# A change to a kernel

A Trainium2 kernel in raw Bass. Each change is traced through the code before it is run; then its result is given, and at the end why.

## The inputs

From the reference program:

~~~python
kernel_name = 'mk_conv_preact_d2_conv_nchw16_0fffe8'
_drawn_inputs = setup_inputs
def setup_inputs(seed: int = 0):
    np.random.seed(seed)
    _w = jnp.asarray
    def _rec_inputs():
        import jax
        import jax.numpy as jnp
        _gk = jax.random.key(seed)
        x = -0.000125 + 0.9999 * jax.random.normal(jax.random.fold_in(_gk, 1), (32, 16, 256, 256), jnp.float32)
        return x
    x = _rec_inputs()
    def _L0_conv_setup():
        import jax, jax.numpy as jnp
        from jax import lax
        import numpy as np
        ACTBIT = 8
        B, CIN, COUT, H, W, K = (32, 16, 16, 256, 256, 3)
        key = jax.random.key(seed)
        k1, k2, k3, k4 = jax.random.split(key, 4)
        x = jax.random.normal(k1, (B, CIN, H, W), dtype=jnp.float32)
        weight_int8 = jnp.round(jnp.clip(jax.random.normal(k2, (COUT, CIN, K, K)) * 40.0, -127.0, 127.0)).astype(jnp.float32)
        delta = jax.random.randint(k3, (COUT,), -8, -4).astype(jnp.float32)
        scale_weight = jnp.exp2(delta).astype(jnp.float32)
        bias = jax.random.normal(k4, (COUT,), dtype=jnp.float32)
        return {'x': x, 'weight_int8': weight_int8, 'scale_weight': scale_weight, 'bias': bias}
    _L0_conv_all = _L0_conv_setup()
    _L0_conv_in = {k: v for k, v in _L0_conv_all.items() if k in ('weight_int8', 'scale_weight', 'bias', )}
    del _L0_conv_all
    def _L1_conv_setup():
        import jax, jax.numpy as jnp
        import numpy as np
        from jax import lax
        K = 3
        P = 1
        _CONV_PAD = K - 1 - P
        def _rconv(a, w):
            return lax.conv_general_dilated(a, w, window_strides=(1, 1), padding=[(_CONV_PAD, _CONV_PAD), (_CONV_PAD, _CONV_PAD)], dimension_numbers=('NCHW', 'OIHW', 'NCHW'))
        key = jax.random.key(seed)
        k1, k2, k3, k4, k5 = jax.random.split(key, 5)
        N, C_IN, C_OUT, H, W = (8, 16, 16, 512, 512)
        x = jax.random.normal(k1, (N, C_IN, H, W), dtype=jnp.float32)
        scale = 1.0 / np.sqrt(C_IN * K * K)
        w_real = jax.random.normal(k2, (C_IN, C_OUT, K, K), dtype=jnp.float32) * scale
        w_imag = jax.random.normal(k3, (C_IN, C_OUT, K, K), dtype=jnp.float32) * scale
        b_real = jax.random.normal(k4, (C_OUT,), dtype=jnp.float32) * scale
        b_imag = jax.random.normal(k5, (C_OUT,), dtype=jnp.float32) * scale
        return {'x': x, 'w_real': w_real, 'w_imag': w_imag, 'b_real': b_real, 'b_imag': b_imag}
    _L1_conv_all = _L1_conv_setup()
    _L1_conv_in = {k: v for k, v in _L1_conv_all.items() if k in ('w_real', 'w_imag', 'b_real', 'b_imag', )}
    del _L1_conv_all
    return {
        "x": x,
        "L0_conv_weight_int8": _L0_conv_in["weight_int8"],
        "L0_conv_scale_weight": _L0_conv_in["scale_weight"],
        "L0_conv_bias": _L0_conv_in["bias"],
        "L1_conv_w_real": _L1_conv_in["w_real"],
        "L1_conv_w_imag": _L1_conv_in["w_imag"],
        "L1_conv_b_real": _L1_conv_in["b_real"],
        "L1_conv_b_imag": _L1_conv_in["b_imag"],
    }
def setup_inputs(seed=0):
    import zlib
    import numpy as np
    out = dict(_drawn_inputs(seed))
    spreads = {}
    factors = {}
    for name, (base, spread) in spreads.items():
        noise = np.random.default_rng([zlib.crc32(name.encode()), seed]).standard_normal(out[name].shape)
        drawn = base * np.exp(spread * noise) if base else spread * noise
        out[name] = jnp.asarray(drawn.astype(out[name].dtype))
    for name, factor in factors.items():
        out[name] = (out[name] * factor).astype(out[name].dtype)
    return out
~~~

## The kernel

This version passes the check below. Parts that the changes do not touch are left out, as marked.

~~~python
from contextlib import ExitStack
import numpy as np
import concourse.bass as bass
from concourse import mybir
B, C, N = 32, 16, 256
F = N // 2
R = 8
HB = N // R
QU = 4
QB = HB // QU
PAIRS = HB // 2
QP = PAIRS // QU
P = R * C
G = 4
HW = N + 2
EPS = 1e-5
MAGIC = 1.5 * 2.0 ** 23
LEVELS = 128.0
CLIP = 127.0
XSCALE = 1.0 / 64
WSCALE = 16.0
ISCALE = 64.0
FIN = XSCALE * WSCALE * ISCALE
XL = F + 4
RUN = 4 * XL
LEAD = 4
PEEL = 1
TURN = 7
STORES = 4
NQ = 8
CONV_OF = [[j] if j < 4 else [2 * j - 4, 2 * j - 3] if j < 10 else [] for j in range(PAIRS)]
BOUND = 5
STATS_AT = 10
IMAGE_AT = 12
AHEAD = 10
TERMS = [(0, 0, 0), (0, 0, 2), (1, 0, 1), (0, 1, 1), (1, 1, 0), (1, 1, 2)]
TABLES = ("dft", "dft_back", "channel", "ident", "inv", "row_mean", "spread", "first_row", "pulse", "group", "mask", "wave_k", "coef_m", "coef_i")
def halves(m):
    hi = m.astype(np.float16)
    return hi, (m - hi.astype(np.float64)).astype(np.float16)
def parts_of(f):
    pr, pi = f.real, f.imag
    return {(0, 0): (pr, -pi), (0, 1): (-pi, -pr), (1, 0): (pi, pr), (1, 1): (pr, -pi)}
def shape_tables():
# ... lines 45 to 75 left out
    tab["first_row"] = np.tile(np.kron(eye, np.arange(R) == 0), (2, 1))
    pulse = np.stack([np.fft.irfft(v * np.ones(F + 1), N) for v in (1, 1j)])
    near, far = pulse[:, :F], pulse[:, :F - 1:-1]
    tab["pulse"] = np.tile(FIN / 2 * np.concatenate([near + far, near - far], 1), (2 * C, 1, 1))
# ... lines 80 to 123 left out
class Tally:
    def __init__(self, engine, sem, base=0):
        self.engine, self.sem, self.base, self.n = engine, sem, base, 0
    def link(self, instruction):
        instruction.then_inc(self.sem, 1)
        self.n += 1
        self.engine.wait_ge(self.sem, self.base + self.n)
def build(nc, x, weight_int8, scale_weight, bias0, w_real, w_imag, b_real, b_imag, out, samples=B):
    fp32, bf16, f16 = mybir.dt.float32, mybir.dt.bfloat16, mybir.dt.float16
    ALU, ACT, AX = mybir.AluOpType, mybir.ActivationFunctionType, mybir.AxisListType
# ... lines 134 to 136 left out
    with ctx:
        def sb(name, shape, dt=fp32):
            return ctx.enter_context(nc.sbuf_tensor(name, shape, dt))
        def pb(name, shape):
            return ctx.enter_context(nc.psum_tensor(name, shape, fp32))
        def sem(name):
            return ctx.enter_context(nc.semaphore(name))
        img = [sb(f"img{i}", [P, HB, N]) for i in range(2)]
        quant = sb("quant", [P, HB, HW], bf16)
        halo = sb("halo", [96, HB, HW], bf16)
# ... lines 147 to 152 left out
        channel = sb("channel", [P, 48])
        zeros = sb("zeros", [P, 96])
        spread = sb("spread", [P, 2 * QB, P], f16)
        first_row = sb("first_row", [2 * C, P], f16)
        impulse = sb("impulse", [2 * C, N], f16)
        group = sb("group", [P, 2, P])
        mask = sb("mask", [P, 78])
        conv0_w = sb("conv0_w", [P, 4, P], bf16)
        image_w = sb("image_w", [48, 2, 4, 2, 2, 48], f16)
        a0 = sb("a0", [P, B])
        b0 = sb("b0", [P, B])
        cst = sb("cst", [P, 8])
        scaled = sb("scaled", [P, 2, N])
        eo = sb("eo", [P, 2, 2, 2, F])
        xt = sb("xt", [P, 2, 2, 2, P])
        xn = sb("xn", [P, 2, 2 * RUN + 4], f16)
        stack = sb("stack", [P, 2, G, RUN], f16)
        y_hi = sb("y_hi", [P, 2, 4, 32, G], f16)
        y_lo = sb("y_lo", [P, 2, 4, 32, G], f16)
        bn = sb("bn", [P, PAIRS, 6])
        row_t = sb("row_t", [P, 2, 48])
        row_n = sb("row_n", [48, 2, 2, XL], f16)
        iy_hi = sb("iy_hi", [P, 2, 3, 3 * C], f16)
        iy_lo = sb("iy_lo", [P, 2, 3, 3 * C], f16)
        im_f = sb("im_f", [P, N])
        images = sb("images", [P, 2, N], f16)
        small = sb("small", [P, 20])
        norm_t = sb("norm", [P, 2, 5])
        norm = [norm_t[:, i] for i in range(2)]
        part_stat, mean_e = small[:, 0:2], small[:, 2:4]
        g_mean, g_var, z_tmp = (small[:, i:i + 2] for i in (4, 6, 8))
        diff = small[:, 10:11]
        bias2, expo, out_scale, image_b = cst[:, 0:2], cst[:, 2:3], cst[:, 3:4], cst[:, 4:5]
        def flat(t):
            names = " ".join("abcdefg"[:len(t.shape) - 1])
            return t.rearrange(f"p {names} -> p ({names})")
# ... lines 189 to 216 left out
        y_ps = [pb(f"y_ps{i}", [P, G, 2, 64]) for i in range(2)]
        fin_ps = pb("fin_ps", [P, 2, 2, F])
        mean_b = pb("mean_b", [P, 512])
        misc_ps = pb("misc_ps", [P, 512])
# ... lines 221 to 224 left out
        stat_ps = misc_ps[:, 452:456]
        load_s = [[sem(f"load{i}{q}") for q in range(QU)] for i in range(2)]
        pair_s = [[sem(f"pair{i}_{j}") for j in range(PAIRS)] for i in range(2)]
        halo_s = [sem(f"halo_s{q}") for q in range(QU)]
        stack_s = [sem(f"stack{b}") for b in range(2)]
        store_s = [sem(f"store{b}") for b in range(STORES)]
        table_s, weight_s, pads_s = sem("table_s"), sem("weight_s"), sem("pads_s")
        p1_dve, p1_act, first_s, setup_p, weights_1 = (sem(n) for n in ("p1_dve", "p1_act", "first_s", "setup_p", "weights_1"))
        gstat_s, gpe_s, gpow_s, gmax_s, gall_s, scale_s = (sem(n) for n in (
            "gstat_s", "gpe_s", "gpow_s", "gmax_s", "gall_s", "scale_s"))
        setup_c = sem("setup_c")
        scaled_s, rounded_s, quant_s = sem("scaled_s"), sem("rounded_s"), sem("quant_s")
        conv_s, x1_s, bn_s = sem("conv_s"), sem("x1_s"), sem("bn_s")
        mean_s, meanc_s = sem("mean_s"), sem("meanc_s")
        bound_c, meane_s, gmean_s, e_s, gvar_s, veps_s, pow_s, zb_s = (sem(n) for n in (
            "bound_c", "meane_s", "gmean_s", "e_s", "gvar_s", "veps_s", "pow_s", "zb_s"))
        rowx_s, rowxh_s, rowxl_s, iy_s, iyh_s, iyl_s, imps_s, imf_s, images_s = (sem(n) for n in (
            "rowx_s", "rowxh_s", "rowxl_s", "iy_s", "iyh_s", "iyl_s", "imps_s", "imf_s",
            "images_s"))
        fold_s, t1_s, t1e_s, dft_s, xhi_s, xlo_s, mix_s, yhi_s, ylo_s, fin_s, even_s, done_s = (sem(n) for n in (
            "fold_s", "t1_s", "t1e_s", "dft_s", "xhi_s", "xlo_s", "mix_s", "yhi_s", "ylo_s", "fin_s", "even_s", "done_s"))
        shift_s = sem("shift_s")
        tick_s = sem("tick_s")
        block = ctx.enter_context(nc.Block())
        def quant_of(j):
            return (1, j + AHEAD) if j < PAIRS - AHEAD else (2, j - PAIRS + AHEAD)
        def periods(engine, period):
            period(-1, 1, False, True, True)
            rounds = (SP2 - 1 - PEEL) // TURN
            for v in range(PEEL):
                for u in range(2):
                    period(v, u, True, True, True)
            if rounds:
                with engine.Fori(0, rounds) as j:
                    for v in range(TURN):
                        for u in range(2):
                            period(TURN * j + v + PEEL, u, True, True, True)
            for v in range(PEEL + rounds * TURN, SP2 - 1):
                for u in range(2):
                    period(v, u, True, True, True)
            period(SP2 - 1, 0, True, True, False)
            period(SP2 - 1, 1, True, False, False)
        def runs(mix, conv, t):
            return mix if t < PAIRS else conv
        def later(s, mix):
            return mix and not (isinstance(s, int) and s == 0)
        def done(s, t):
            return PAIRS * s + t + 1 + LEAD
        def stored(s, t):
            return 32 * (PAIRS // STORES * s + t // STORES + 1) + 1
        def loaded(i):
            return 16 * (SP2 - 1 + NQ) if isinstance(i, int) and i == SP2 - 1 else 16 * (i + 1)
        def wait_stacked(engine, s, t):
            count = 64 * (PAIRS // 2 * s + t // 2 + 1)
            if not (isinstance(count, int) and count <= 0):
                engine.wait_ge(stack_s[t % 2], count)
        def natural(t, part):
            return xn[:, t % 2, 0:2 * RUN].rearrange("p (m l x) -> p m l x", m=4, l=2)[:, :, part, 2:2 + F]
        def in_order(y, t):
            return y[:, t % 2].rearrange("p m x g -> p (m x) g")
        y_by_group = [y[:].rearrange("p g b x -> p (b x) g") for y in y_ps]
        @block.sync
        def _(sp):
            def load(k, u, q):
                src = x[k].rearrange("c (h r) w -> c r h w", r=R)
                for r in range(QB):
                    sp.dma_start(img[u][:, QB * q + r, :], src[:, :, QB * q + r, :]).then_inc(load_s[u][q], 16)
            def load_pair(k, u, j):
                src = x[k].rearrange("c (h r) w -> c r h w", r=R)
                for hb in (2 * j, 2 * j + 1):
                    sp.dma_start(img[u][:, hb, :], src[:, :, hb, :]).then_inc(pair_s[u][j], 16)
            def load_runs(k, u, q):
                src = x[k].rearrange("c (r h) w -> (c r) h w", r=R)
                sp.dma_start(img[u][:, QB * q:QB * q + QB, :], src[:, QB * q:QB * q + QB, :]).then_inc(load_s[u][q], 16)
            for u in range(2):
                for q in range(QU):
# ... lines 301 to 344 left out
            def halo_rows(k, c):
                sp.wait_ge(quant_s, PAIRS * k + QP * (c + 1))
                sp.sem_inc(tick_s, 1)
                sp.wait_ge(conv_s, PAIRS * k + QP * min(c + 2, QU))
                sp.sem_inc(tick_s, 1)
                lo, hi = QB * c, QB * c + QB
                for side, rows, f, l, to in ((0, slice(R - 1, P, R), lo, min(hi, HB - 1), lo + 1),
                                             (1, slice(0, P - R + 1, R), max(lo, 1), hi, max(lo, 1) - 1)):
                    run = (l - f) * HW - 2
                    src = quant_f[rows, f * HW:f * HW + run]
                    src = bass.AP(src.tensor, src.offset, [list(src.ap[0]), [1, 3], [1, run]])
                    sp.dma_start(halo_f[48 * side:48 * side + 48, to * HW:to * HW + run], src).then_inc(halo_s[c], 16)
            def restack(s, t):
                sp.wait_ge(mix_s, done(s, t - 2))
                sp.sem_inc(tick_s, 1)
                sp.wait_ge(xlo_s, done(s, t))
                sp.sem_inc(tick_s, 1)
                for shift in range(2):
                    for part in range(2):
                        first = RUN * part + 2 * shift + 1 - part
                        sp.dma_start(stack[2 * shift + part:P:4, t % 2],
                                     xn[:, t % 2, first:first + RUN]).then_inc(stack_s[t % 2], 16)
            def period(i, u, mix, conv, ahead):
                s = 2 * i + u
                for t in range(PAIRS):
                    if mix and t >= 3 and ahead:
                        sp.wait_ge(store_s[(t - 3) % STORES], stored(s, t - 3))
                        sp.sem_inc(tick_s, 1)
                        load_pair(s + 2, u, t - 3)
                    if later(s, mix) and t < 3 and conv:
                        sp.wait_ge(store_s[(t - 3) % STORES], stored(s - 1, t + PAIRS - 3))
                        sp.sem_inc(tick_s, 1)
                        load_pair(s + 1, 1 - u, t + PAIRS - 3)
                    if runs(mix, conv, t + 3):
                        restack(s, t + 3)
                    if t in (2, 6) and conv:
                        halo_rows(s + 1, t // 4 + 2)
                    if t in (10, 14) and ahead:
                        halo_rows(s + 2, t // 4 - 2)
            for u in range(2):
                for q in range(QU):
                    sp.wait_ge(p1_dve, (samples - 2 + u) * QU + q + 1)
                    sp.sem_inc(tick_s, 1)
                    sp.wait_ge(p1_act, (samples + u) * QU + q + 1)
                    sp.sem_inc(tick_s, 1)
            for b in range(STORES):
                sp.sem_inc(store_s[b], 1)
            for u in range(2):
                for j in range(PAIRS):
                    sp.sem_inc(pair_s[u][j], 1)
            for c in range(2):
                halo_rows(0, c)
            periods(sp, period)
            for b in range(STORES):
                sp.wait_ge(store_s[b], 32 * PAIRS // STORES * samples + 1)
        @block.scalar
        def _(act):
            act.sem_inc(p1_act, 8)
            for q in (t1e_s, xhi_s, yhi_s):
                act.sem_inc(q, LEAD)
            act.sem_inc(meanc_s, 1)
            act.wait_ge(pads_s, 1)
            junk = [quant[:, QB * a:QB * a + QB, 1:N + 1] for a in range(4)]
            def image_sums(i, u, k):
                n = 2 * i + u
                first = neg_first[:, bass.ds(k, 1)]
                for q in range(QU):
                    act.wait_ge(load_s[u][q], loaded(i))
                    act.wait_ge(p1_act, QU * n + q + 7)
                    act.sem_inc(tick_s, 1)
                    if q == 0:
                        nc.scalar.activation(first, img[u][:, 0, 0:1], ACT.Copy, scale=-1.0).then_inc(first_s, 1)
                        act.wait_ge(first_s, n + 1)
                        act.sem_inc(tick_s, 1)
                    rows = img[u][:, QB * q:QB * q + QB, :]
                    nc.scalar.activation(junk[q % 2], rows, ACT.Identity, bias=first,
                                         accum_out=p1[:, 0, bass.ds(k, 1), q])
                    nc.scalar.activation(junk[2 + q % 2], rows, ACT.Square, bias=first,
                                         accum_out=p1[:, 1, bass.ds(k, 1), q]).then_inc(p1_act, 1)
            with act.Fori(0, SP2 - 1) as i:
                for u in range(2):
                    image_sums(i, u, 2 * i + u + 2)
            for u in range(2):
                image_sums(SP2 - 1, u, u)
            def scale_pair(i, u, j):
                k = 2 * i + u
                if not (isinstance(i, int) and i == 0):
                    act.wait_ge(pair_s[u][j], 32 * i + 1)
                act.wait_ge(rounded_s, PAIRS * k + j)
                act.sem_inc(tick_s, 1)
                nc.scalar.activation(scaled[:], img[u][:, 2 * j:2 * j + 2, :], ACT.Identity,
                                     bias=b0[:, bass.ds(k, 1)], scale=a0[:, bass.ds(k, 1)]).then_inc(scaled_s, 1)
            def turn_out(s, t):
                act.wait_ge(t1_s, done(s, t))
                act.wait_ge(dft_s, done(s, t - 2))
                nc.scalar.activation(xt[:, t % 2], t1_ps[:], ACT.Copy).then_inc(t1e_s, 1)
            def x_high(s, u, t):
                v = (u + t // PAIRS) % 2
                act.wait_ge(dft_s, done(s, t))
                wait_stacked(act, s, t - 2)
                nc.scalar.activation(natural(t, 0), x_ps[:].rearrange("p q b k -> p (q b) k"), ACT.Identity,
                                     scale=norm[v][:, 4:5]).then_inc(xhi_s, 1)
            def y_high(s, t):
                act.wait_ge(mix_s, done(s, t))
                act.wait_ge(fin_s, done(s, t - 2))
                nc.scalar.activation(in_order(y_hi, t), y_by_group[t % 2], ACT.Copy).then_inc(yhi_s, 1)
            def store(s, u, t):
                act.wait_ge(done_s, done(s, t))
                act.sem_inc(tick_s, 1)
                dst = out[s].rearrange("c (h r) w -> c r h w", r=R)
                for hb in (2 * t, 2 * t + 1):
                    act.dma_start(dst[:, :, hb, :], img[u][:, hb, :]).then_inc(store_s[t % STORES], 16)
            def period(i, u, mix, conv, ahead):
                s = 2 * i + u
                for t in range(PAIRS):
                    if runs(mix, conv, t + 4):
                        turn_out(s, t + 4)
                    if conv and t == IMAGE_AT + 3:
                        act.wait_ge(iy_s, s + 2)
                        nc.scalar.activation(iy_hi[:], iy_ps[:, :, None, :].to_broadcast([P, 2, 3, 48]),
                                             ACT.Copy).then_inc(iyh_s, 1)
                    if runs(mix, conv, t + 3):
                        x_high(s, u, t + 3)
                    if conv if t < PAIRS - AHEAD else ahead:
                        d, jq = quant_of(t)
                        scale_pair(i + (u + d) // 2, (u + d) % 2, jq)
                    if runs(mix, conv, t + 1):
                        y_high(s, t + 1)
                    if conv and t == IMAGE_AT:
                        act.wait_ge(mean_s, s + 2)
                        nc.scalar.activation(row_t[:, 0, :], mean_ps[0], ACT.Copy)
                        nc.scalar.activation(row_t[:, 1, :], mean_ps[1], ACT.Copy).then_inc(meanc_s, 1)
                    if conv and t == IMAGE_AT + 1:
                        act.wait_ge(rowx_s, s + 2)
                        nc.scalar.activation(row_n[:, :, 0, 2:2 + F], row_x_ps, ACT.Identity,
                                             scale=norm[1 - u][0:48, 3:4]).then_inc(rowxh_s, 1)
                    if conv and t == IMAGE_AT + 3:
                        act.wait_ge(imps_s, s + 2)
                        nc.scalar.activation(im_f[:, 0:F], image_ps[:, 0, :], ACT.Identity, bias=image_b)
                        nc.scalar.activation(im_f[:, F:N], image_ps[:, 1, :], ACT.Copy).then_inc(imf_s, 1)
                    if mix and t >= 2:
                        store(s, u, t - 2)
                    if later(s, mix) and t < 2:
                        store(s - 1, 1 - u, t + PAIRS - 2)
            act.wait_ge(scale_s, 1)
            for j in range(AHEAD):
                scale_pair(0, 0, j)
            periods(act, period)
            for t in (PAIRS - 2, PAIRS - 1):
                store(samples - 1, 1, t)
        @block.gpsimd
        def _(pool):
            pool.sem_inc(fold_s, LEAD)
            setup = Tally(pool, setup_p)
            for tile in (cst[:], quant[:, :, 0:1], quant[:, :, N + 1:N + 2], stack_f[:, 288:576], stack_f[:, 720:864],
                         halo[:, 0, :], halo[:, HB - 1, :]):
                setup.link(nc.gpsimd.memset(tile, 0.0))
            setup.link(nc.gpsimd.memset(expo, -0.5))
            pool.sem_inc(pads_s, 1)
            for tile in (image_f, zeros[:], row_n[:], conv0_w[:]):
                setup.link(nc.gpsimd.memset(tile, 0.0))
            pool.wait_ge(table_s, 16 * len(TABLES))
            pool.wait_ge(weight_s, 16 * (8 + R + 6 + 2 + 3 + 2 + 4))
            setup.link(nc.gpsimd.tensor_scalar(image_b, image_b, FIN, None, ALU.mult))
            for t in range(2):
                nc.gpsimd.tensor_tensor(taps_d[:, t, 0], raw[:, t, :, 0, :], raw[:, t, :, 2, :], ALU.add)
                setup.link(nc.gpsimd.tensor_tensor(taps_d[:, t, 1], raw[:, t, :, 2, :], raw[:, t, :, 0, :], ALU.subtract))
            for m in range(3):
                started = set()
                for i, (f, t, b) in enumerate(TERMS):
                    acc = factors[:, m, 32 * f + 16 * t:32 * f + 16 * t + 16]
                    for part in range(2):
                        taps = (raw[:, part, :, 1, 2 - b], taps_d[:, part, 0, :, 2 - b], taps_d[:, part, 1, :, 2 - b])[m]
                        one = coef_m[:, m // 2, i, part:part + 1]
                        if (f, t) in started:
                            setup.link(nc.gpsimd.tensor_scalar(term, taps, one, None, ALU.mult))
                            setup.link(nc.gpsimd.tensor_tensor(acc, acc, term, ALU.add))
                        else:
                            setup.link(nc.gpsimd.tensor_scalar(acc, taps, one, None, ALU.mult))
                        started.add((f, t))
            for t in range(2):
                for q in range(2):
# ... lines 527 to 567 left out
            def factor(m):
                return factors[:, m, None, :].to_broadcast([P, G, 64])
            base = setup.n
            pool.sem_inc(weights_1, 1)
            with pool.Fori(0, HB) as hb:
# ... lines 573 to 576 left out
                def link(instruction):
                    step[0] += 1
                    instruction.then_inc(setup_p, 1)
                    pool.wait_ge(setup_p, base + 8 * hb + step[0])
                    pool.sem_inc(tick_s, 1)
                pool.wait_ge(weights_1, hb + 1)
                pool.sem_inc(tick_s, 1)
                link(nc.gpsimd.tensor_tensor(t0, factor(1), waves[0], ALU.mult))
                link(nc.gpsimd.tensor_tensor(t1, factor(2), waves[1], ALU.mult))
                link(nc.gpsimd.tensor_tensor(t0, t0, t1, ALU.add))
                link(nc.gpsimd.tensor_tensor(t0, t0, factor(0), ALU.add))
                for rr in range(2):
                    link(nc.gpsimd.tensor_scalar(spaced[:, :, :, rr], t0.rearrange("p g (a o) -> p (g a) o", o=C),
                                                 mask[:, rr:rr + 1], None, ALU.mult))
                link(nc.gpsimd.tensor_copy(at[0], whole))
                link(nc.gpsimd.tensor_tensor(at[1], whole, at[0], ALU.subtract))
                pool.sem_inc(weights_1, 1)
            pool.wait_ge(gpow_s, 1)
            nc.gpsimd.tensor_tensor(p1_u[:, 0:samples], p1_v[:, 0:samples], expo.to_broadcast([P, samples]), ALU.pow).then_inc(gpow_s, 1)
            pool.wait_ge(gmax_s, 1)
            nc.gpsimd.partition_all_reduce(gmax, p1_max, P, bass.bass_isa.ReduceOp.max).then_inc(gall_s, 1)
            def fold(s, u, t):
                v, at = (u + t // PAIRS) % 2, t % PAIRS
                rows = img[v][:, 2 * at:2 * at + 2, :]
                pool.wait_ge(zb_s, s + 1 + t // PAIRS)
                pool.wait_ge(t1_s, done(s, t - 2))
                pool.sem_inc(tick_s, 1)
                even, odd = eo[:, t % 2, :, 0, :], eo[:, t % 2, :, 1, :]
                nc.gpsimd.tensor_scalar(even, rows[:, :, 0:F], norm[v][:, 2:3], None, ALU.add).then_inc(shift_s, 1)
                nc.gpsimd.tensor_tensor(odd, rows[:, :, 0:F], rows[:, :, N - 1:F - 1:-1], ALU.subtract)
                pool.wait_ge(shift_s, done(s, t) - LEAD)
                nc.gpsimd.tensor_tensor(even, even, rows[:, :, N - 1:F - 1:-1], ALU.add).then_inc(fold_s, 1)
            def period(i, u, mix, conv, ahead):
                s = 2 * i + u
                for t in range(PAIRS):
                    if runs(mix, conv, t + 4):
                        fold(s, u, t + 4)
                    if conv and t == STATS_AT + 1:
                        pool.wait_ge(veps_s, s + 2)
                        nc.gpsimd.tensor_tensor(norm[1 - u][:, 0:2], g_var, expo.to_broadcast([P, 2]),
                                                ALU.pow).then_inc(pow_s, 1)
            periods(pool, period)
        @block.vector
        def _(dve):
            for q in (xlo_s, ylo_s, done_s, x1_s):
                dve.sem_inc(q, LEAD)
            setup = Tally(dve, setup_c)
            def image_bounds(i, u, k):
                for q in range(QU):
                    dve.wait_ge(load_s[u][q], loaded(i))
                    rows = img[u][:, QB * q:QB * q + QB, :]
                    nc.vector.tensor_reduce(p1[:, 2, bass.ds(k, 1), q], rows, AX.XY, ALU.max)
                    nc.vector.tensor_reduce(p1[:, 3, bass.ds(k, 1), q], rows, AX.XY,
                                            ALU.min).then_inc(p1_dve, 1)
            with dve.Fori(0, SP2 - 1) as i:
                for u in range(2):
                    image_bounds(i, u, 2 * i + u + 2)
            for u in range(2):
                image_bounds(SP2 - 1, u, u)
            dve.wait_ge(p1_dve, samples * QU)
            dve.wait_ge(p1_act, 8 + samples * QU)
            dve.wait_ge(table_s, 16 * len(TABLES))
            S_ = slice(0, samples)
            cnt = float(HB * N)
            setup.link(nc.vector.tensor_reduce(p1_t[:, S_], p1[:, 0, S_, :], AX.X, ALU.add))
            setup.link(nc.vector.tensor_scalar(p1_t[:, S_], p1_t[:, S_], 1.0 / cnt, None, ALU.mult))
            setup.link(nc.vector.tensor_reduce(p1_v[:, S_], p1[:, 1, S_, :], AX.X, ALU.add))
            setup.link(nc.vector.tensor_tensor(p1_u[:, S_], p1_t[:, S_], p1_t[:, S_], ALU.mult))
            setup.link(nc.vector.scalar_tensor_tensor(p1_v[:, S_], p1_v[:, S_], 1.0 / cnt, p1_u[:, S_],
                                                      ALU.mult, ALU.subtract))
            nc.vector.tensor_tensor(p1_m[:, S_], p1_t[:, S_], neg_first[:, S_], ALU.subtract).then_inc(gstat_s, 1)
            dve.wait_ge(gstat_s, 1)
            dve.wait_ge(gpe_s, 1)
            setup.link(nc.vector.tensor_copy(p1_w[:, S_], misc_ps[:, 0:samples]))
            setup.link(nc.vector.tensor_tensor(p1_t[:, S_], p1_m[:, S_], p1_w[:, S_], ALU.subtract))
            setup.link(nc.vector.tensor_tensor(p1_t[:, S_], p1_t[:, S_], p1_t[:, S_], ALU.mult))
            nc.vector.tensor_tensor(p1_m[:, S_], p1_t[:, S_], p1_v[:, S_], ALU.add).then_inc(gstat_s, 1)
            dve.wait_ge(gpe_s, 2)
            nc.vector.tensor_scalar(p1_v[:, S_], misc_ps[:, 32:32 + samples], EPS, None, ALU.add).then_inc(gpow_s, 1)
            dve.wait_ge(gpow_s, 2)
            setup.link(nc.vector.tensor_reduce(p1_t[:, S_], p1[:, 2, S_, :], AX.X, ALU.max))
# ... lines 658 to 671 left out
            def round_pair(k, j, first=False):
                c = j // QP
                if not first:
                    dve.wait_ge(conv_s, PAIRS * k + QP * (c + 1))
                    dve.wait_ge(halo_s[c], 32 * k)
                dve.wait_ge(scaled_s, PAIRS * k + j + 1)
                rows = quant[:, 2 * j:2 * j + 2, 1:N + 1]
                nc.vector.tensor_scalar(rows, scaled[:], MAGIC, MAGIC, ALU.add, ALU.subtract).then_inc(rounded_s, 1)
                dve.wait_ge(rounded_s, PAIRS * k + j + 1)
                nc.vector.tensor_scalar(rows, rows, CLIP, -CLIP, ALU.min, ALU.max).then_inc(quant_s, 1)
            def x_low(s, u, t):
                v = (u + t // PAIRS) % 2
                dve.wait_ge(xhi_s, done(s, t))
                nc.vector.scalar_tensor_tensor(natural(t, 1), x_ps[:].rearrange("p q b k -> p (q b) k"), norm[v][:, 4:5],
                                               natural(t, 0), ALU.mult, ALU.subtract).then_inc(xlo_s, 1)
            def y_low(s, t):
                dve.wait_ge(yhi_s, done(s, t))
                nc.vector.tensor_tensor(in_order(y_lo, t), y_by_group[t % 2], in_order(y_hi, t), ALU.subtract).then_inc(ylo_s, 1)
            def layer0_pair(k, u, c):
                m = PAIRS * k + c
                rows = img[u][:, 2 * c:2 * c + 2, :]
                dve.wait_ge(conv_s, m + 1 + PAIRS)
                nc.vector.scalar_tensor_tensor(rows, conv_ps[:], out_scale, rows, ALU.mult, ALU.add).then_inc(x1_s, 1)
                dve.wait_ge(x1_s, done(k, c))
                nc.vector.bn_stats(bn[:, c, :], rows).then_inc(bn_s, 1)
            def finish_pair(s, u, t):
                rows = img[u][:, 2 * t:2 * t + 2, :]
                near, far = rows[:, :, 0:F], rows[:, :, N - 1:F - 1:-1]
                even, odd = fin_ps[:, :, 0, :], fin_ps[:, :, 1, :]
                dve.wait_ge(fin_s, done(s, t))
                nc.vector.scalar_tensor_tensor(near, even, 1.0 / FIN, near, ALU.mult, ALU.add).then_inc(even_s, 1)
                nc.vector.scalar_tensor_tensor(far, even, 1.0 / FIN, far, ALU.mult, ALU.add).then_inc(even_s, 1)
                dve.wait_ge(even_s, 2 * (PAIRS * s + t) + 1)
                nc.vector.scalar_tensor_tensor(near, odd, 1.0 / FIN, near, ALU.mult, ALU.add)
                dve.wait_ge(even_s, 2 * (PAIRS * s + t) + 2)
                nc.vector.scalar_tensor_tensor(far, odd, -1.0 / FIN, far, ALU.mult, ALU.add).then_inc(done_s, 1)
            def stats_mean(k):
                dve.wait_ge(bn_s, PAIRS * (k + 1))
                dve.sem_inc(tick_s, 1)
                nc.vector.bn_aggr(part_stat, bn[:].rearrange("p a b -> p (a b)")).then_inc(bound_c, 1)
                dve.wait_ge(bound_c, BOUND * k + 1)
                nc.vector.tensor_tensor(mean_e[:, 0:1], part_stat[:, 0:1], bias2[:, 0:1], ALU.add).then_inc(meane_s, 1)
            def stats_var(k):
                ch = Tally(dve, bound_c, BOUND * k + 1)
                dve.wait_ge(meane_s, k + 1)
                dve.wait_ge(gmean_s, k + 1)
                ch.link(nc.vector.tensor_copy(g_mean, stat_ps[:, 0:2]))
                ch.link(nc.vector.tensor_tensor(diff, mean_e[:, 0:1], g_mean[:, 0:1], ALU.subtract))
                nc.vector.scalar_tensor_tensor(mean_e[:, 1:2], diff, diff, part_stat[:, 1:2],
                                               ALU.mult, ALU.add).then_inc(e_s, 1)
                ch.link(nc.vector.tensor_tensor(z_tmp, bias2, g_mean, ALU.subtract))
                dve.wait_ge(gvar_s, k + 1)
                nc.vector.tensor_scalar(g_var, stat_ps[:, 2:4], EPS, None, ALU.add).then_inc(veps_s, 1)
            def stats_out(k, u):
                dve.wait_ge(pow_s, k + 1)
                nc.vector.tensor_scalar(norm[u][:, 4:5], norm[u][:, 0:1], XSCALE, None, ALU.mult)
                nc.vector.tensor_scalar(norm[u][:, 3:4], norm[u][:, 1:2], XSCALE, None, ALU.mult)
                nc.vector.tensor_scalar(norm[u][:, 2:3], z_tmp[:, 0:1], 2.0, None, ALU.mult).then_inc(zb_s, 1)
                dve.wait_ge(zb_s, k + 1)
            def row_low(k, u):
                dve.wait_ge(rowxh_s, k + 1)
                nc.vector.scalar_tensor_tensor(row_n[:, :, 1, 2:2 + F], row_x_ps, norm[u][0:48, 3:4], row_n[:, :, 0, 2:2 + F],
                                               ALU.mult, ALU.subtract).then_inc(rowxl_s, 1)
            def iy_low(k):
                dve.wait_ge(iyh_s, k + 1)
                nc.vector.tensor_tensor(iy_lo[:], iy_ps[:, :, None, :].to_broadcast([P, 2, 3, 48]), iy_hi[:],
                                        ALU.subtract).then_inc(iyl_s, 1)
            def images_first(k):
                dve.wait_ge(imf_s, k + 1)
                nc.vector.tensor_copy(images[:, 0, :], im_f[:]).then_inc(bound_c, 1)
                dve.wait_ge(bound_c, BOUND * k + BOUND)
                nc.vector.scalar_tensor_tensor(images[:, 0, :], images[:, 0, :], mask[:, 76:77], im_f[:], ALU.mult,
                                               ALU.add).then_inc(images_s, 1)
            def images_second(k):
                dve.wait_ge(images_s, 2 * k + 1)
                nc.vector.tensor_scalar(images[:, 1, :], images[:, 0, :], mask[:, 3:4], None, ALU.mult).then_inc(images_s, 1)
            def period(i, u, mix, conv, ahead):
                s = 2 * i + u
                for t in range(PAIRS):
                    pairs = CONV_OF[t] if conv else []
                    if mix:
                        y_low(s, t)
                    if mix and t == 0:
                        images_second(s)
                    if conv and t == STATS_AT:
                        stats_mean(s + 1)
                    if conv and t == STATS_AT + 1:
                        stats_out(s + 1, 1 - u)
                    if conv and t == IMAGE_AT + 2:
                        row_low(s + 1, 1 - u)
                    if runs(mix, conv, t + 3):
                        x_low(s, u, t + 3)
                    if conv and t == IMAGE_AT + 3:
                        iy_low(s + 1)
                    if pairs:
                        layer0_pair(s + 1, 1 - u, pairs[0])
                    if conv and t == STATS_AT:
                        stats_var(s + 1)
                    if conv if t < PAIRS - AHEAD else ahead:
                        d, jq = quant_of(t)
                        round_pair(s + d, jq, not mix and d == 1)
                    for c in pairs[1:]:
                        layer0_pair(s + 1, 1 - u, c)
                    if mix:
                        finish_pair(s, u, t)
                    if conv and t == IMAGE_AT + 3:
                        images_first(s + 1)
# ... lines 779 to 783 left out
        def _(pe):
            for q in (t1_s, dft_s, mix_s, fin_s):
                pe.sem_inc(q, LEAD)
            pe.sem_inc(conv_s, PAIRS)
            pe.wait_ge(table_s, 16 * len(TABLES))
            pe.wait_ge(gstat_s, 1)
            nc.tensor.matmul(misc_ps[:, 0:samples], group[:, 0, :], p1_m[:, 0:samples], start=True,
                             stop=True).then_inc(gpe_s, 1)
            pe.wait_ge(gstat_s, 2)
            nc.tensor.matmul(misc_ps[:, 32:32 + samples], group[:, 0, :], p1_m[:, 0:samples], start=True,
                             stop=True).then_inc(gpe_s, 1)
            def turn_pair(s, t):
                pe.wait_ge(fold_s, done(s, t))
                pe.wait_ge(t1e_s, done(s, t - 1))
                for b in range(2):
                    for e in range(2):
                        last = nc.tensor.transpose(t1_ps[:, b, e, :], eo[:, t % 2, b, e, :], ident[:])
                last.then_inc(t1_s, 1)
            def dft_pair(s, t):
                pe.wait_ge(t1e_s, done(s, t))
                pe.wait_ge(xlo_s, done(s, t - 1))
                for b in range(2):
                    for q in range(2):
                        last = nc.tensor.matmul(x_ps[:, q, b, :], xt[:, t % 2, b, q, :], dft[:, q, :], start=True, stop=True)
                last.then_inc(dft_s, 1)
            def mix_pair(s, t):
                at = t % PAIRS
                wait_stacked(pe, s, t)
                pe.wait_ge(ylo_s, done(s, t - 2))
                seq = [(f, of, part) for of, part in ((0, 0), (0, 1), (1, 0)) for f in range(2)]
                for b in range(2):
                    for g in range(G):
                        for i, (f, of, part) in enumerate(seq):
                            first = XL * (2 * b + of) + f
                            last = nc.tensor.matmul(y_ps[t % 2][:, g, b, :], stack[:, t % 2, g, first:first + F],
                                                    mix_w[:, 2 * at + b, g, f, part, :], start=i == 0, stop=i == 5)
                last.then_inc(mix_s, 1)
            def finish_pair(s, t):
                pe.wait_ge(ylo_s, done(s, t))
                pe.wait_ge(done_s, done(s, t - 1))
                if t == 0 or t == PAIRS // 2:
                    pe.wait_ge(images_s, 2 * s + (1 if t == 0 else 2))
                for b in range(2):
                    hb = 2 * t + b
                    v, at = hb // (2 * QB), hb % (2 * QB)
                    to = fin_ps[:, b].rearrange("p e w -> p (e w)")
                    nc.tensor.matmul(to, spread[:, at, :], images[:, v, :], start=True, stop=False)
                    if hb == 0:
                        nc.tensor.matmul(to, first_row[:], impulse[:], start=False, stop=False)
                    for q in range(2):
                        for y, part in ((y_hi, 0), (y_hi, 1), (y_lo, 0)):
                            last = nc.tensor.matmul(fin_ps[:, b, q, :], y[:, t % 2, 2 * b + q].rearrange("p x g -> p (x g)"), inv[:, q, part, :],
                                                    start=False, stop=q == 1 and y is y_lo)
                last.then_inc(fin_s, 1)
            def conv_pair(k, c):
                q = c // QP
                pe.wait_ge(quant_s, PAIRS * k + QP * (q + 1))
                pe.wait_ge(halo_s[q], 32 * (k + 1))
                if c % QP == QP - 1 and q + 1 < QU:
                    pe.wait_ge(halo_s[q + 1], 32 * (k + 1))
                pe.wait_ge(x1_s, done(k, c - 1))
                for dw in range(3):
                    nc.tensor.matmul(conv_ps[:], conv0_w[:, dw, :], quant[:, 2 * c:2 * c + 2, dw:dw + N],
                                     start=dw == 0, stop=False)
                nc.tensor.matmul(conv_ps[:], conv0_w[0:96, 3, :], halo[:, 2 * c:2 * c + 2, 0:N], start=False,
                                 stop=True).then_inc(conv_s, 1)
            def row_means(k, u, c):
                pe.wait_ge(x1_s, done(k, c))
                if c == 0:
                    pe.wait_ge(meanc_s, k + 1)
                    nc.tensor.matmul(mean_b[:, 0:96], ident[:], zeros[:], start=True, stop=False)
                for hb in (2 * c, 2 * c + 1):
                    for half in range(2):
                        nc.tensor.matmul(mean_ps[half], img[u][:, hb, F * half:F * half + F], row_mean[:, hb, :],
                                         start=False, stop=False)
            def centre_rows(k, u):
                pe.wait_ge(zb_s, k + 1)
                for half in range(2):
                    last = nc.tensor.matmul(mean_ps[half], norm[u][:, 2:3].to_broadcast([P, P]), channel[:],
                                            start=False, stop=half == 1)
                last.then_inc(mean_s, 1)
            def group_stat(k, sem_in, col, sem_out):
                pe.wait_ge(sem_in, k + 1)
                for layout in range(2):
                    at = 2 * col + layout
                    last = nc.tensor.matmul(stat_ps[:, at:at + 1], group[:, layout, :], mean_e[:, col:col + 1],
                                            start=True, stop=True)
                last.then_inc(sem_out, 1)
            def dft_rows(k):
                pe.wait_ge(meanc_s, k + 2)
                for q in range(2):
                    nc.tensor.matmul(row_x_ps[:, q, :], row_t[:, 0, :], dft[:, q, :], start=True, stop=False)
                    last = nc.tensor.matmul(row_x_ps[:, q, :], row_t[:, 1, :], dft_back[:, q, :], start=False, stop=True)
                last.then_inc(rowx_s, 1)
            def mix_rows(k):
                pe.wait_ge(rowxl_s, k + 1)
                for q in range(2):
                    for off in range(4):
                        for i, (of, part) in enumerate(((0, 0), (0, 1), (1, 0))):
                            first = off + 1 - q
                            last = nc.tensor.matmul(iy_ps, row_n[:, q, of, first:first + F],
                                                    image_w[:, q, off, part].rearrange("p t x -> p (t x)"),
                                                    start=q == 0 and off == 0 and i == 0, stop=q == 1 and off == 3 and i == 2)
                last.then_inc(iy_s, 1)
            def finish_rows(k):
                pe.wait_ge(iyl_s, k + 1)
                for q in range(2):
                    for i, (y, part) in enumerate(((iy_hi, 0), (iy_hi, 1), (iy_lo, 0))):
                        last = nc.tensor.matmul(image_ps[:, q, :], y[:, q].rearrange("p d x -> p (d x)")[:, 0:P], inv[:, q, part, :],
                                                start=i == 0, stop=i == 2)
                last.then_inc(imps_s, 1)
            def period(i, u, mix, conv, ahead):
                s = 2 * i + u
                for t in range(PAIRS):
                    pairs = CONV_OF[t] if conv else []
                    if runs(mix, conv, t + 4):
                        turn_pair(s, t + 4)
                    if runs(mix, conv, t + 3):
                        dft_pair(s, t + 3)
                    if conv and t == STATS_AT:
                        row_means(s + 1, 1 - u, PAIRS - 1)
                        group_stat(s + 1, meane_s, 0, gmean_s)
                    if conv and t == IMAGE_AT:
                        centre_rows(s + 1, 1 - u)
                    for c in pairs[:1]:
                        if c:
                            row_means(s + 1, 1 - u, c - 1)
                        conv_pair(s + 1, c)
                    if conv and t == IMAGE_AT + 2:
                        mix_rows(s + 1)
                    if runs(mix, conv, t + 1):
                        mix_pair(s, t + 1)
                    for c in pairs[1:]:
                        row_means(s + 1, 1 - u, c - 1)
                        conv_pair(s + 1, c)
                    if conv and t == STATS_AT:
                        group_stat(s + 1, e_s, 1, gvar_s)
                    if mix:
                        finish_pair(s, t)
                    if conv and t == IMAGE_AT + 3:
                        finish_rows(s + 1)
                    if conv and t == IMAGE_AT + 1:
                        dft_rows(s + 1)
            pe.wait_ge(weights_1, HB + 1)
            periods(pe, period)
_INS = ["x", "L0_conv_weight_int8", "L0_conv_scale_weight", "L0_conv_bias", "L1_conv_w_real",
        "L1_conv_w_imag", "L1_conv_b_real", "L1_conv_b_imag"]
def kernel(**inputs):
# ... lines 932 to 935 left out
    for name in _INS:
        a = np.ascontiguousarray(inputs[name])
        arrays[f"in_{name}"] = a
        args.append(nc.dram_tensor(f"in_{name}", a.shape, mybir.dt.from_np(a.dtype), kind="ExternalInput").ap())
    args.append(nc.dram_tensor("out", (B, C, N, N), mybir.dt.float32, kind="ExternalOutput").ap())
# ... lines 941 to 944 left out
~~~

## The check

Each version is built for the chip and then run in the instruction-level simulator with its race detector on. The run must end, and the outputs must be finite and agree with the reference within bounds. A version can fail by a data race, a semaphore race, a deadlock, NaN or inf, wrong values, a read of memory that it has not written, or a refusal by the build. The simulator fills memory that was never written with NaN and refuses most reads of bytes that still belong to an earlier tile.

## Change 1, to the kernel above

~~~diff
--- before.py
+++ after.py
@@ -165,6 +165,7 @@
         scaled = sb("scaled", [P, 2, N])
         eo = sb("eo", [P, 2, 2, 2, F])
         xt = sb("xt", [P, 2, 2, 2, P])
+        odd_part = sb("odd_part", [P, 2, 2, F])
         xn = sb("xn", [P, 2, 2 * RUN + 4], f16)
         stack = sb("stack", [P, 2, G, RUN], f16)
         y_hi = sb("y_hi", [P, 2, 4, 32, G], f16)
@@ -241,8 +242,8 @@
         rowx_s, rowxh_s, rowxl_s, iy_s, iyh_s, iyl_s, imps_s, imf_s, images_s = (sem(n) for n in (
             "rowx_s", "rowxh_s", "rowxl_s", "iy_s", "iyh_s", "iyl_s", "imps_s", "imf_s",
             "images_s"))
-        fold_s, t1_s, t1e_s, dft_s, xhi_s, xlo_s, mix_s, yhi_s, ylo_s, fin_s, even_s, done_s = (sem(n) for n in (
-            "fold_s", "t1_s", "t1e_s", "dft_s", "xhi_s", "xlo_s", "mix_s", "yhi_s", "ylo_s", "fin_s", "even_s", "done_s"))
+        fold_s, t1_s, t1e_s, dft_s, xhi_s, xlo_s, mix_s, yhi_s, ylo_s, fin_s, even_s, odd_s, done_s = (sem(n) for n in (
+            "fold_s", "t1_s", "t1e_s", "dft_s", "xhi_s", "xlo_s", "mix_s", "yhi_s", "ylo_s", "fin_s", "even_s", "odd_s", "done_s"))
         shift_s = sem("shift_s")
         tick_s = sem("tick_s")
         block = ctx.enter_context(nc.Block())
@@ -400,7 +401,7 @@
         @block.scalar
         def _(act):
             act.sem_inc(p1_act, 8)
-            for q in (t1e_s, xhi_s, yhi_s):
+            for q in (t1e_s, xhi_s, yhi_s, odd_s):
                 act.sem_inc(q, LEAD)
             act.sem_inc(meanc_s, 1)
             act.wait_ge(pads_s, 1)
@@ -448,6 +449,10 @@
                 act.wait_ge(mix_s, done(s, t))
                 act.wait_ge(fin_s, done(s, t - 2))
                 nc.scalar.activation(in_order(y_hi, t), y_by_group[t % 2], ACT.Copy).then_inc(yhi_s, 1)
+            def odd_out(s, t):
+                act.wait_ge(fin_s, done(s, t))
+                act.wait_ge(done_s, done(s, t - 2))
+                nc.scalar.activation(odd_part[:, t % 2], fin_ps[:, :, 1, :], ACT.Copy, scale=1.0 / FIN).then_inc(odd_s, 1)
             def store(s, u, t):
                 act.wait_ge(done_s, done(s, t))
                 act.sem_inc(tick_s, 1)
@@ -482,6 +487,8 @@
                         act.wait_ge(imps_s, s + 2)
                         nc.scalar.activation(im_f[:, 0:F], image_ps[:, 0, :], ACT.Identity, bias=image_b)
                         nc.scalar.activation(im_f[:, F:N], image_ps[:, 1, :], ACT.Copy).then_inc(imf_s, 1)
+                    if mix:
+                        odd_out(s, t)
                     if mix and t >= 2:
                         store(s, u, t - 2)
                     if later(s, mix) and t < 2:
@@ -495,6 +502,7 @@
         @block.gpsimd
         def _(pool):
             pool.sem_inc(fold_s, LEAD)
+            pool.sem_inc(done_s, LEAD)
             setup = Tally(pool, setup_p)
             for tile in (cst[:], quant[:, :, 0:1], quant[:, :, N + 1:N + 2], stack_f[:, 288:576], stack_f[:, 720:864],
                          halo[:, 0, :], halo[:, HB - 1, :]):
@@ -606,19 +614,32 @@
                 nc.gpsimd.tensor_tensor(odd, rows[:, :, 0:F], rows[:, :, N - 1:F - 1:-1], ALU.subtract)
                 pool.wait_ge(shift_s, done(s, t) - LEAD)
                 nc.gpsimd.tensor_tensor(even, even, rows[:, :, N - 1:F - 1:-1], ALU.add).then_inc(fold_s, 1)
+            def unfold(s, u, t):
+                rows, odd = img[u][:, 2 * t:2 * t + 2, :], odd_part[:, t % 2]
+                near, far = rows[:, :, 0:F], rows[:, :, N - 1:F - 1:-1]
+                pool.wait_ge(even_s, done(s, t))
+                pool.sem_inc(tick_s, 1)
+                pool.wait_ge(odd_s, done(s, t))
+                pool.sem_inc(tick_s, 1)
+                nc.gpsimd.tensor_tensor(near, near, odd, ALU.add)
+                nc.gpsimd.tensor_tensor(far, far, odd, ALU.subtract).then_inc(done_s, 1)
             def period(i, u, mix, conv, ahead):
                 s = 2 * i + u
                 for t in range(PAIRS):
                     if runs(mix, conv, t + 4):
                         fold(s, u, t + 4)
+                    if mix and t >= 1:
+                        unfold(s, u, t - 1)
                     if conv and t == STATS_AT + 1:
                         pool.wait_ge(veps_s, s + 2)
                         nc.gpsimd.tensor_tensor(norm[1 - u][:, 0:2], g_var, expo.to_broadcast([P, 2]),
                                                 ALU.pow).then_inc(pow_s, 1)
+                if mix:
+                    unfold(s, u, PAIRS - 1)
             periods(pool, period)
         @block.vector
         def _(dve):
-            for q in (xlo_s, ylo_s, done_s, x1_s):
+            for q in (xlo_s, ylo_s, even_s, x1_s):
                 dve.sem_inc(q, LEAD)
             setup = Tally(dve, setup_c)
             def image_bounds(i, u, k):
@@ -697,14 +718,10 @@
             def finish_pair(s, u, t):
                 rows = img[u][:, 2 * t:2 * t + 2, :]
                 near, far = rows[:, :, 0:F], rows[:, :, N - 1:F - 1:-1]
-                even, odd = fin_ps[:, :, 0, :], fin_ps[:, :, 1, :]
+                even = fin_ps[:, :, 0, :]
                 dve.wait_ge(fin_s, done(s, t))
-                nc.vector.scalar_tensor_tensor(near, even, 1.0 / FIN, near, ALU.mult, ALU.add).then_inc(even_s, 1)
+                nc.vector.scalar_tensor_tensor(near, even, 1.0 / FIN, near, ALU.mult, ALU.add)
                 nc.vector.scalar_tensor_tensor(far, even, 1.0 / FIN, far, ALU.mult, ALU.add).then_inc(even_s, 1)
-                dve.wait_ge(even_s, 2 * (PAIRS * s + t) + 1)
-                nc.vector.scalar_tensor_tensor(near, odd, 1.0 / FIN, near, ALU.mult, ALU.add)
-                dve.wait_ge(even_s, 2 * (PAIRS * s + t) + 2)
-                nc.vector.scalar_tensor_tensor(far, odd, -1.0 / FIN, far, ALU.mult, ALU.add).then_inc(done_s, 1)
             def stats_mean(k):
                 dve.wait_ge(bn_s, PAIRS * (k + 1))
                 dve.sem_inc(tick_s, 1)
@@ -820,7 +837,8 @@
                 last.then_inc(mix_s, 1)
             def finish_pair(s, t):
                 pe.wait_ge(ylo_s, done(s, t))
-                pe.wait_ge(done_s, done(s, t - 1))
+                pe.wait_ge(even_s, done(s, t - 1))
+                pe.wait_ge(odd_s, done(s, t - 1))
                 if t == 0 or t == PAIRS // 2:
                     pe.wait_ge(images_s, 2 * s + (1 if t == 0 else 2))
                 for b in range(2):
~~~

### Trace

1. The diff, hunk by hunk.
- New SBUF tensor `odd_part` `[P, 2, 2, F]`, fp32.
- New semaphore `odd_s`.
- ScalarE presets `odd_s` by `LEAD`.
- New `odd_out`: ScalarE reads `fin_ps[:, :, 1, :]`, writes `odd_part[:, t % 2]`, waits on `fin_s` and `done_s`, increments `odd_s`.
- ScalarE `period` calls `odd_out(s, t)` under `mix`, before `store`.
- GpSimd presets `done_s`.
- New `unfold`: GpSimd waits on `even_s` and `odd_s`, updates `near` and `far` of `img[u]`, increments `done_s`. It is called for `t - 1`, and for `PAIRS - 1` after the loop.
- VectorE presets `even_s` in place of `done_s`.
- VectorE `finish_pair` keeps the two reads of `fin_ps[:, :, 0, :]`, increments `even_s` once, and drops two waits and the odd terms.
- TensorE `finish_pair` waits on `even_s` and `odd_s` in place of `done_s`.

2. Constants. `F` = 128, `HB` = 32, `PAIRS` = 16, `LEAD` = 4, so `done(s, t)` = 16s + t + 5. `FIN` = 16. `odd_part` takes 2·2·128·4 = 2048 bytes a partition. Several allocations are in lines left out, so the SBUF total cannot be formed. `odd_s` is one more semaphore on the list.

3. Semaphore counts. `even_s`, `odd_s` and `done_s` each start at 4 and gain 1 for each pair of a `mix` period. The first period, `period(-1, 1, False, True, True)`, has `mix` false and adds nothing.
- Pair (0, 0) brings each to 5 = `done(0, 0)`.
- Pair (0, 15) brings each to 20 = `done(1, -1)`.
- Pair (31, 15) brings each to 516 = `done(31, 15)`, the value that the last `store(samples - 1, 1, 15)` needs.

Each semaphore has one incrementing engine, and that engine also issues its preset. The old count `2 * (PAIRS * s + t) + 1` on `even_s` is removed along with its only waits. No count disagrees.

4. PSUM layout. `fin_ps = pb("fin_ps", [P, 2, 2, F])` is 512 fp32 values, 2048 bytes a partition, on all 128 partitions. TensorE writes `fin_ps[:, b]` flattened, 256 columns for each `b`. The even part covers columns 0–127 and 256–383, the odd part columns 128–255 and 384–511. The Trainium skill, "PSUM — Partial Sum Buffer", gives a bank as 2 KiB. If the tensor starts on a bank boundary, both parts lie in one bank. If it straddled two banks, a boundary at column 256 would still leave an even and an odd block in each. Either way even and odd columns share a bank, in all four quadrants.

5. Are the two readers of `fin_ps` ordered? VectorE runs `dve.wait_ge(fin_s, done(s, t))`, then two `scalar_tensor_tensor` reads of `even`. ScalarE runs `act.wait_ge(fin_s, done(s, t))` and `act.wait_ge(done_s, done(s, t - 2))`, then reads the odd part.
- Trip (0, 0): both need `fin_s` ≥ 5. ScalarE also needs `done_s` ≥ 3, which the preset of 4 meets. The same increment, `last.then_inc(fin_s, 1)`, releases both.
- Trip (0, 7): both need `fin_s` ≥ 12. `done_s` ≥ 10 is `unfold` of pair 5, which follows the VectorE read of pair 5, not of pair 7.
- Trip (31, 15): `fin_s` ≥ 516 and `done_s` ≥ 514, the same pattern.

Earlier waits on each queue could still give an indirect order. Before `odd_out(s, t)`, ScalarE runs `turn_out(t + 4)`, `x_high(t + 3)`, `scale_pair` and `y_high(t + 1)`. The wait in `scale_pair` on `rounded_s` covers the previous `round_pair`, from trip t − 1. `y_high` waits on `mix_s` for t + 1, which follows `ylo_s` of t − 1. `x_high` waits on `dft_s`, which follows `xlo_s` of t + 2, issued in trip t − 1. VectorE issues all of these before its `finish_pair(s, u, t)`, so none follows that read.

In the other direction, VectorE never waits on `odd_s`. Its waits on `yhi_s` (t), `xhi_s` (t + 3) and `scaled_s` name ScalarE instructions issued before `odd_out(s, t)`.

The same skill page states that any two different engines on one bank and quadrant collide, a ScalarE read against a VectorE read included, whether they touch the same bytes or disjoint columns. The two reads are unordered on every pair, first at (0, 0). This is a PSUM bank conflict.

6. The other shared PSUM reads, for comparison. `y_low` waits on `yhi_s` before it reads `y_ps`. `x_low` waits on `xhi_s`, `iy_low` on `iyh_s` and `row_low` on `rowxh_s`. Each ScalarE and VectorE pair on one PSUM tensor has a chain of this kind. The new pair on `fin_ps` has none.

7. TensorE overwriting `fin_ps`. Pair t waits on `even_s` and `odd_s` at `done(s, t - 1)`. For (0, 1) both must reach 5. `odd_s` rides on the only ScalarE read. `even_s` rides on the second VectorE read, and the first read shares that in-order queue. The write follows both readers.

8. `odd_part` slots. Slot `t % 2` is written by `odd_out(s, t)` and read by `unfold` only after `pool.wait_ge(odd_s, done(s, t))`, so nothing unwritten is read. Reuse at t + 2 waits on `done_s` of pair t, attached to the `far` instruction that reads the slot last. Across periods, (1, 0) needs `done_s` ≥ 19, pair (0, 14), which is slot 0. The slot matches.

9. `img` updates. `unfold` follows the VectorE writes through `even_s`. `near` is columns 0–127 and `far` is 255 down to 128, so the two GpSimd instructions touch disjoint bytes. Both cover all 128 partitions in place, so no core reads another core's output. The `near` instructions carry no increment of their own on either engine, and the count rides on the following instruction. The Trainium skill, "GPSIMD Engine Reference", gives completion only once all eight cores finish, each working through its share in turn. `store` still waits on `done_s`. The neighbouring `fold(s, u, t + 4)` reads other rows, or `img[1 - u]` when t + 4 ≥ 16.

10. Legality and values. GpSimd touches only SBUF in `unfold`. ScalarE reads fp32 PSUM with an immediate scale, as `ACT.Copy` permits. `near + odd/16` and `far − odd/16` reproduce the removed terms, and 1/16 is exact.

11. Deadlock? In trip t GpSimd runs `fold(t + 4)` and then `unfold(t - 1)`, which needs ScalarE and VectorE work of trip t − 1. `odd_out(t)` needs `unfold(t - 2)`, from GpSimd trip t − 1. `fold(t + 4)` needs `t1_s` of t + 2, issued in TensorE trip t − 2. TensorE `turn_pair(t + 4)` needs `fold(t + 4)`, which sits behind `unfold(t - 2)`, or `unfold(s - 1, 15)` at t = 0. Both depend on TensorE `finish_pair` of earlier trips. Every edge points backwards, and the last period has `mix` true, so `unfold(31, 1, 15)` runs.

12. Weighing. Counts, slots, values and progress hold. An SBUF refusal for 2 KiB more cannot be judged from the printed lines. The one fault that follows from them is in step 5: ScalarE and VectorE read the bank of `fin_ps` with no semaphore between them, on every schedule, from pair (0, 0). The race detector is expected to report it as a PSUM bank conflict.

Verdict before the run: it fails with a data race (chance of passing: 12 in 100).

### Result

The version failed with a data race.

~~~text
PsumBankConflict: PSUM bank conflict (core 0): Activation READ(fin_ps) and the earlier DVE READ(fin_ps) both use PSUM bank 5, partitions 0-31, and nothing orders them: the earlier instruction is DVE instruction #390 and engine Activation is only synchronized with DVE instructions through #382.
Prior Instruction I-21886 : DVE TensorScalarPtr out=[dt.float32@img0_set+255:[[8192, 128], [256, 2], [-1, 128]]] in=[dt.float32@fin_ps_set:[[512, 128], [256, 2], [1, 128]], 0.0625, dt.float32@img0_set+255:[[8192, 128], [256, 2], [-1, 128]]] op0=AluOpType.mult reverse0=False op1=AluOpType.add reverse1=False apply_transpose=False is_tensor_scalar_addr=False is_scalar_tensor_tensor=True is_tensor_tensor_scan=False negate_second_output=False  update:S[even_s]++1
Current Instruction I-7509 : ACT Activation wait:S[done_s]>=3 out=[dt.float32@odd_part_set:[[512, 128], [1, 256]]] in=[dt.float32@fin_ps_set+128:[[512, 128], [256, 2], [1, 128]], 0, 0.0625, 0] func=ActivationFunctionType.Copy  update:S[odd_s]++1
~~~

## Trying a fix

Step 5 found it. The current Activation READ is `odd_out(0, 0)`, with its `done_s` >= 3; the earlier one, DVE #390, is the `far` read in VectorE's `finish_pair`, reported on partitions 0-31 of bank 5. ScalarE knows VectorE only through #382. The repair must order the two readers.

~~~diff
--- before.py
+++ after.py
@@ -452,4 +452,5 @@
             def odd_out(s, t):
                 act.wait_ge(fin_s, done(s, t))
+                act.wait_ge(even_s, done(s, t))
                 act.wait_ge(done_s, done(s, t - 2))
                 nc.scalar.activation(odd_part[:, t % 2], fin_ps[:, :, 1, :], ACT.Copy, scale=1.0 / FIN).then_inc(odd_s, 1)
~~~

`even_s` reaches `done(s, t)` on VectorE's second read of pair t, behind its first, so ScalarE reads `fin_ps` after both. The risk is a cycle: VectorE's trip t up to `finish_pair` needs only `yhi_s`, `xhi_s`, `scaled_s` and image work that ScalarE issues before `odd_out(s, t)`, and TensorE's `finish_pair(s, t)` needs `odd_s` only of pair t - 1. No cycle appears; a hidden later fault remains possible. Chance of passing: 88 in 100.

The patched version passed the check.

The pass shows that, with `act.wait_ge(even_s, done(s, t))`, the check finds no conflict, cycle or wrong value; the patched version was not run on a chip. The patch cures the fault and keeps the whole change, but gives up the overlap of the two `fin_ps` reads. The forecast's "needs only" is false: VectorE also waits on `fin_s`, `conv_s` and `halo_s`, and in trip 11 on `pow_s`, from other engines.

## Why change 1 failed

The deciding rule comes from the Trainium skill, "PSUM — Partial Sum Buffer": two engines on one bank and quadrant at once collide, reads against reads and disjoint columns included. In the printed lines of the original kernel only VectorE read `fin_ps`, so no order between readers was needed.

A run on a chip can go wrong too: by that page, such reads, if they overlap in time, raise `PSUM_COLLISION` (status 1004) and mostly return wrong data.

The trace in hindsight. Step 5 decided it, resting on the bank arithmetic of step 4: the even and the odd read share a bank. The run also settles the SBUF space doubt of steps 2 and 12, which rested on left-out allocations: the build accepted the 2048 further bytes. The trace named no second fault, and the patched version showed none. Steps 7 and 9 let one increment cover the instruction before it; the patched version keeps those lines, which settles the check only.

To carry over. When part of a PSUM evacuation moves to a second engine, check whether both readers touch one bank and quadrant. Waiting on the same producer semaphore does not order them; if they share one, one reader must follow the completion of the other's read, for example by a direct wait or through a chain of waits.
